# Cross-attention start-up overlap (query hand-off, second half of the value projection, spread copy) and a rebalanced schedule of deferred expert steps

A Trainium2 kernel in raw Bass, reviewed for correctness before it was run.

## The reference

~~~python
import numpy as np
import jax
import jax.numpy as jnp
def _softmax(x, axis=-1):
    return jax.nn.softmax(x, axis=axis)
def _gelu(x):
    return jax.nn.gelu(x, approximate=True)
def _silu(x):
    return jax.nn.silu(x)
def _sigmoid(x):
    return jax.nn.sigmoid(x)
def _layernorm(x, axis=-1, eps=1e-05):
    m = jnp.mean(x, axis=axis, keepdims=True)
    v = jnp.var(x, axis=axis, keepdims=True)
    return (x - m) / jnp.sqrt(v + eps)
def _scatter_add(tgt, idx, src, axis=0):
    return tgt.at[idx].add(src)
def _segment_sum(src, seg, n):
    return jax.ops.segment_sum(src, seg, n)
kernel_name = 'mk_decoder_postln_d1_seqx_r2_c605c0'
def setup_inputs(seed: int=0):
    np.random.seed(seed)
    _w = jnp.asarray
    def _rec_inputs():
        import jax
        import jax.numpy as jnp
        _rk = jax.random.key(seed)
        x = 4.136e-05 + 0.9999 * jax.random.normal(jax.random.fold_in(_rk, 1), (8, 512, 512), jnp.float32)
        _lenS = 512 - jax.random.randint(jax.random.fold_in(_rk, 7), (8,), 0, max(1, 512 // 4) + 1, jnp.int32)
        _lenS2 = 120 - jax.random.randint(jax.random.fold_in(_rk, 8), (8,), 0, max(1, 120 // 4) + 1, jnp.int32)
        _ctx_1024P = jax.random.normal(jax.random.fold_in(_rk, 11), (8, 16, 512), jnp.float32)
        _ctx_1024c = jax.random.dirichlet(jax.random.fold_in(_rk, 511), 0.3 * jnp.ones((16,), jnp.float32), (8, 120))
        _ctx_1024t = jnp.einsum('bsk,bkd->bsd', _ctx_1024c, _ctx_1024P)
        _ctx_1024t = _ctx_1024t * jax.lax.rsqrt(jnp.mean(jnp.square(_ctx_1024t)) + 1e-12) * 0.953939
        ctx_1024 = 7.22013e-05 + 1.00017 * (_ctx_1024t + 0.3 * jax.random.normal(jax.random.fold_in(_rk, 611), (8, 120, 512), jnp.float32))
        return (x, ctx_1024)
    x, ctx_1024 = _rec_inputs()
    def _L0_attn_setup():
        import jax, jax.numpy as jnp
        import numpy as np
        B, N, D = (4, 1024, 512)
        H = 16
        HD = D // H
        SCALE = 1.0 / HD
        NEG = -10000.0
        THETA = 10000.0
        def _rope(t):
            d, n = (t.shape[-1], t.shape[-2])
            inv_freq = 1.0 / THETA ** (jnp.arange(0, d, 2, dtype=jnp.float32) / d)
            ang = jnp.arange(n, dtype=jnp.float32)[:, None] * inv_freq[None, :]
            cos = jnp.repeat(jnp.cos(ang), 2, axis=-1)
            sin = jnp.repeat(jnp.sin(ang), 2, axis=-1)
            x1, x2 = (t[..., ::2], t[..., 1::2])
            rot = jnp.stack([-x2, x1], axis=-1).reshape(t.shape)
            return t * cos + rot * sin
        key = jax.random.key(seed)
        ks = jax.random.split(key, 6)
        s = (1.0 / D) ** 0.5
        return {'x': jax.random.normal(ks[0], (B, N, D), jnp.float32), 'Wq': jax.random.normal(ks[1], (D, D), jnp.float32) * s, 'Wk': jax.random.normal(ks[2], (D, D), jnp.float32) * s, 'Wv': jax.random.normal(ks[3], (D, D), jnp.float32) * s, 'Wo': jax.random.normal(ks[4], (D, D), jnp.float32) * s, 'bo': jnp.zeros((D,), jnp.float32)}
    _L0_attn_all = _L0_attn_setup()
    _L0_attn_in = {k: v for k, v in _L0_attn_all.items() if k in ('Wq', 'Wk', 'Wv', 'Wo', 'bo')}
    del _L0_attn_all
    def _L0_xattn_setup():
        import jax, jax.numpy as jnp
        import numpy as np
        B, L_Q, L_KV, D, H = (4, 1024, 1024, 512, 16)
        key = jax.random.key(seed)
        ks = jax.random.split(key, 11)
        s = 0.02
        return {'kv': jax.random.normal(ks[0], (B, L_KV, D), dtype=jnp.float32), 'q': jax.random.normal(ks[1], (B, L_Q, D), dtype=jnp.float32), 'Wq': jax.random.normal(ks[2], (D, D), dtype=jnp.float32) * s, 'bq': jnp.zeros((D,), dtype=jnp.float32), 'Wk': jax.random.normal(ks[3], (D, D), dtype=jnp.float32) * s, 'bk': jnp.zeros((D,), dtype=jnp.float32), 'Wv': jax.random.normal(ks[4], (D, D), dtype=jnp.float32) * s, 'bv': jnp.zeros((D,), dtype=jnp.float32), 'Wo': jax.random.normal(ks[5], (D, D), dtype=jnp.float32) * s, 'bo': jnp.zeros((D,), dtype=jnp.float32)}
    _L0_xattn_all = _L0_xattn_setup()
    _L0_xattn_in = {k: v for k, v in _L0_xattn_all.items() if k in ('Wq', 'bq', 'Wk', 'bk', 'Wv', 'bv', 'Wo', 'bo')}
    del _L0_xattn_all
    def _L0_ffn_setup():
        import jax, jax.numpy as jnp
        import numpy as np
        HID = 512
        INTER = 2048
        RDIM = 128
        HEADS = 4
        NUM_EXPERTS = 8192
        NUM_KEYS = 128
        TOPK = 8
        B, T = (2, 1024)
        key = jax.random.key(seed)
        ks = jax.random.split(key, 8)
        s = lambda fan_in: 1.0 / np.sqrt(fan_in)
        return {'hidden_states': jax.random.normal(ks[0], (B, T, HID), jnp.float32), 'Wq': jax.random.normal(ks[1], (HEADS * RDIM, HID), jnp.float32) * s(HID), 'keys': jax.random.normal(ks[2], (HEADS, NUM_KEYS, 2, RDIM // 2), jnp.float32) * s(RDIM // 2), 'down_embed': jax.random.normal(ks[3], (NUM_EXPERTS, HID), jnp.float32) * 0.02, 'up_embed': jax.random.normal(ks[4], (NUM_EXPERTS, HID), jnp.float32) * 0.02, 'Wg': jax.random.normal(ks[5], (INTER, HID), jnp.float32) * s(HID), 'Wu': jax.random.normal(ks[6], (INTER, HID), jnp.float32) * s(HID), 'Wd': jax.random.normal(ks[7], (HID, INTER), jnp.float32) * s(INTER)}
    _L0_ffn_all = _L0_ffn_setup()
    _L0_ffn_in = {k: v for k, v in _L0_ffn_all.items() if k in ('Wq', 'keys', 'down_embed', 'up_embed', 'Wg', 'Wu', 'Wd')}
    del _L0_ffn_all
    return {'x': x, 'ctx_1024': ctx_1024, 'L0_attn_Wq': _L0_attn_in['Wq'], 'L0_attn_Wk': _L0_attn_in['Wk'], 'L0_attn_Wv': _L0_attn_in['Wv'], 'L0_attn_Wo': _L0_attn_in['Wo'], 'L0_attn_bo': _L0_attn_in['bo'], 'L0_xattn_Wq': _L0_xattn_in['Wq'], 'L0_xattn_bq': _L0_xattn_in['bq'], 'L0_xattn_Wk': _L0_xattn_in['Wk'], 'L0_xattn_bk': _L0_xattn_in['bk'], 'L0_xattn_Wv': _L0_xattn_in['Wv'], 'L0_xattn_bv': _L0_xattn_in['bv'], 'L0_xattn_Wo': _L0_xattn_in['Wo'], 'L0_xattn_bo': _L0_xattn_in['bo'], 'L0_ffn_Wq': _L0_ffn_in['Wq'], 'L0_ffn_keys': _L0_ffn_in['keys'], 'L0_ffn_down_embed': _L0_ffn_in['down_embed'], 'L0_ffn_up_embed': _L0_ffn_in['up_embed'], 'L0_ffn_Wg': _L0_ffn_in['Wg'], 'L0_ffn_Wu': _L0_ffn_in['Wu'], 'L0_ffn_Wd': _L0_ffn_in['Wd']}
def reference(x, ctx_1024, L0_attn_Wq, L0_attn_Wk, L0_attn_Wv, L0_attn_Wo, L0_attn_bo, L0_xattn_Wq, L0_xattn_bq, L0_xattn_Wk, L0_xattn_bk, L0_xattn_Wv, L0_xattn_bv, L0_xattn_Wo, L0_xattn_bo, L0_ffn_Wq, L0_ffn_keys, L0_ffn_down_embed, L0_ffn_up_embed, L0_ffn_Wg, L0_ffn_Wu, L0_ffn_Wd):
    import jax
    import jax.numpy as jnp
    def _L0_attn_ref(x, Wq, Wk, Wv, Wo, bo):
        import jax, jax.numpy as jnp
        import numpy as np
        B, N, D = (4, 1024, 512)
        H = 16
        HD = D // H
        SCALE = 1.0 / HD
        NEG = -10000.0
        THETA = 10000.0
        def _rope(t):
            d, n = (t.shape[-1], t.shape[-2])
            inv_freq = 1.0 / THETA ** (jnp.arange(0, d, 2, dtype=jnp.float32) / d)
            ang = jnp.arange(n, dtype=jnp.float32)[:, None] * inv_freq[None, :]
            cos = jnp.repeat(jnp.cos(ang), 2, axis=-1)
            sin = jnp.repeat(jnp.sin(ang), 2, axis=-1)
            x1, x2 = (t[..., ::2], t[..., 1::2])
            rot = jnp.stack([-x2, x1], axis=-1).reshape(t.shape)
            return t * cos + rot * sin
        b, n, _ = x.shape
        q = (x @ Wq.T).reshape(b, n, H, HD).transpose(0, 2, 1, 3)
        k = (x @ Wk.T).reshape(b, n, H, HD).transpose(0, 2, 1, 3)
        v = (x @ Wv.T).reshape(b, n, H, HD).transpose(0, 2, 1, 3)
        q = _rope(q)
        k = _rope(k)
        i = jnp.arange(n)
        add_mask = jnp.where(i[:, None] >= i[None, :], 0.0, NEG).astype(x.dtype)
        scores = jnp.einsum('bhqd,bhkd->bhqk', q, k) * SCALE + add_mask
        attn = jax.nn.softmax(scores, axis=-1)
        out = jnp.einsum('bhqk,bhkd->bhqd', attn, v)
        out = out.transpose(0, 2, 1, 3).reshape(b, n, H * HD)
        return out @ Wo.T + bo
    def _L0_xattn_ref(kv, q, Wq, bq, Wk, bk, Wv, bv, Wo, bo):
        import jax, jax.numpy as jnp
        import numpy as np
        B, L_Q, L_KV, D, H = (4, 1024, 1024, 512, 16)
        Bb, Lkv, Dm = kv.shape
        Lq = q.shape[1]
        hd = Dm // H
        scale = hd ** (-0.5)
        qh = (q @ Wq.T + bq).reshape(Bb, Lq, H, hd).transpose(0, 2, 1, 3)
        kh = (kv @ Wk.T + bk).reshape(Bb, Lkv, H, hd).transpose(0, 2, 1, 3)
        vh = (kv @ Wv.T + bv).reshape(Bb, Lkv, H, hd).transpose(0, 2, 1, 3)
        scores = jnp.einsum('bhqd,bhkd->bhqk', qh, kh) * scale
        mask = jnp.arange(Lkv)[None, :] <= jnp.arange(Lq)[:, None]
        scores = jnp.where(mask[None, None], scores, -jnp.inf)
        attn = jax.nn.softmax(scores, axis=-1)
        out = jnp.einsum('bhqk,bhkd->bhqd', attn, vh)
        out = out.transpose(0, 2, 1, 3).reshape(Bb, Lq, Dm)
        return out @ Wo.T + bo
    def _L0_ffn_ref(hidden_states, Wq, keys, down_embed, up_embed, Wg, Wu, Wd):
        import jax, jax.numpy as jnp
        import numpy as np
        HID = 512
        INTER = 2048
        RDIM = 128
        HEADS = 4
        NUM_EXPERTS = 8192
        NUM_KEYS = 128
        TOPK = 8
        B, T = (2, 1024)
        b, t, _ = hidden_states.shape
        q = hidden_states @ Wq.T
        q = q.reshape(b, t, 2, HEADS, RDIM // 2)
        q = jnp.transpose(q, (2, 0, 1, 3, 4))
        sim = jnp.einsum('pbthn,hkpn->pbthk', q, keys)
        sx, ix = jax.lax.top_k(sim[0], TOPK)
        sy, iy = jax.lax.top_k(sim[1], TOPK)
        all_scores = (sx[..., :, None] + sy[..., None, :]).reshape(b, t, HEADS, TOPK * TOPK)
        all_indices = (ix[..., :, None] * NUM_KEYS + iy[..., None, :]).reshape(b, t, HEADS, TOPK * TOPK)
        scores, pk = jax.lax.top_k(all_scores, TOPK)
        indices = jnp.take_along_axis(all_indices, pk, axis=-1)
        down = down_embed[indices]
        up = up_embed[indices]
        w = jnp.einsum('btd,bthkd->bthk', hidden_states, down)
        w = jax.nn.silu(w) * jax.nn.softmax(scores, axis=-1)
        experts_states = jnp.einsum('bthk,bthkd->btd', w, up)
        mlp = jax.nn.silu(hidden_states @ Wg.T) * (hidden_states @ Wu.T) @ Wd.T
        return mlp + experts_states
    x = _layernorm(x + _L0_attn_ref(x, L0_attn_Wq, L0_attn_Wk, L0_attn_Wv, L0_attn_Wo, L0_attn_bo), axis=-1)
    x = _layernorm(x + _L0_xattn_ref(ctx_1024, x, L0_xattn_Wq, L0_xattn_bq, L0_xattn_Wk, L0_xattn_bk, L0_xattn_Wv, L0_xattn_bv, L0_xattn_Wo, L0_xattn_bo), axis=-1)
    x = _layernorm(x + _L0_ffn_ref(x, L0_ffn_Wq, L0_ffn_keys, L0_ffn_down_embed, L0_ffn_up_embed, L0_ffn_Wg, L0_ffn_Wu, L0_ffn_Wd), axis=-1)
    return x
_drawn_inputs = setup_inputs
def setup_inputs(seed=0):
    import zlib
    import numpy as np
    out = dict(_drawn_inputs(seed))
    spreads = {'L0_attn_bo': (0.0, 0.1),
     'L0_xattn_bq': (0.0, 0.8),
     'L0_xattn_bk': (0.0, 0.8),
     'L0_xattn_bv': (0.0, 0.1),
     'L0_xattn_bo': (0.0, 0.1)}
    factors = {'L0_attn_Wq': 2.709,
     'L0_xattn_Wq': 6.244,
     'L0_xattn_Wk': 6.147,
     'L0_ffn_Wq': 8.0,
     'L0_ffn_keys': 8.0,
     'L0_ffn_down_embed': 6.229,
     'L0_ffn_up_embed': 6.534}
    for name, (base, spread) in spreads.items():
        noise = np.random.default_rng([zlib.crc32(name.encode()), seed]).standard_normal(out[name].shape)
        drawn = base * np.exp(spread * noise) if base else spread * noise
        out[name] = jnp.asarray(drawn.astype(out[name].dtype))
    for name, factor in factors.items():
        out[name] = (out[name] * factor).astype(out[name].dtype)
    return out
~~~

## The kernel before

This version passed the check below.

Parts that the change does not touch are left out, as marked.

~~~python
from contextlib import ExitStack
import numpy as np
import concourse.bass as bass
from concourse import mybir
from concourse.alu_op_type import AluOpType as ALU
F32 = mybir.dt.float32
F16 = mybir.dt.float16
BF16 = mybir.dt.bfloat16
I32 = mybir.dt.int32
U32 = mybir.dt.uint32
ACT = mybir.ActivationFunctionType
AX = mybir.AxisListType
P = 128
B = 8
N = 512
D = 512
TT = N // P
CC = D // P
H = 16
HD = D // H
LKV = 120
EPS = 1e-5
SELF_SCALE = 1.0 / HD
CROSS_SCALE = float(HD) ** -0.5
CAUSAL_ADD = -10000.0
HUGE = 2.0 ** 60
PAIRS = H // 2
SELF_UNITS = TT * PAIRS
CROSS_UNITS = TT * 2
UNITS = SELF_UNITS + CROSS_UNITS
EH = 4
KEYS = 128
TOPK = 8
EXPERTS = 8192
SEL = EH * TOPK
EROW = 2 * D
LAST = EXPERTS - 1
INTER = 2048
CHUNKS = INTER // P
PIECE = 1024
RING = 6
W_Q, W_K, W_V, W_O, W_K2, W_Q2, W_V2, W_O2, W_FQ = range(0, 18, 2)
W_MLP = 18
PIECES = W_MLP + 3 * (CHUNKS // 2)
assert PIECES % RING == 0
LAPS = PIECES // RING
SLOTS = 16
GATHERS = TT * SEL
EUNITS = TT * EH
STEPS = 2 * TOPK + 2
AHEAD = 2
NOW_UNITS = 8
NOW_STEPS = NOW_UNITS * STEPS
NOW = NOW_UNITS * TOPK
MLP_STEPS = [12] * 2 + [13] * 8 + [10, 6]
assert len(MLP_STEPS) == CHUNKS - TT and sum(MLP_STEPS) == NOW_STEPS
ROTATIONS = 2 * CC
PLACES = ([9]
          + [3] * 4 + [4] * 4 + [2]
          + [0, 2, 2, 2, 2, 2, 0, 0]
          + [1, 0, 1, 5, 0, 0, 1, 1]
          + [1, 1, 2, 5, 1, 1, 2, 2]
          + [2, 3, 3, 7, 1, 1, 3, 4]
          + [10, 12, 10]
          + [1, 2, 2, 1, 5, 1, 3, 0])
START, FIRST_ROTATION = 0, 1
BESIDE_V = FIRST_ROTATION + ROTATIONS
FIRST_SELF = BESIDE_V + 1
BESIDE_OUT = FIRST_SELF + SELF_UNITS
BESIDE_NORM, BESIDE_Q2 = BESIDE_OUT + 1, BESIDE_OUT + 2
FIRST_CROSS = BESIDE_Q2 + 1
assert len(PLACES) == FIRST_CROSS + CROSS_UNITS and sum(PLACES) == (EUNITS - NOW_UNITS) * STEPS
assert PLACES[START] <= TOPK + 1
SELF_END = SELF_UNITS + 6
def deferred_steps(place):
    first = NOW_STEPS + sum(PLACES[:place])
    return range(first, first + PLACES[place])
def cross_tile(i):
    return (i + 1) % TT
def mlp_steps(k):
    first = sum(MLP_STEPS[:k - TT])
    return range(first, first + MLP_STEPS[k - TT])
def rows_left(steps):
    unit, s = divmod(steps, STEPS)
    return unit * TOPK + max(0, s - TOPK - 2) // 2 * 2
def deferred_rows(place):
    before = NOW_STEPS + sum(PLACES[:place])
    after = before + PLACES[place]
    return range(min(GATHERS, rows_left(before) + SLOTS), min(GATHERS, rows_left(after) + SLOTS))
def at(b, per_batch, k):
    return b * per_batch + k
def earlier(b):
    return not (isinstance(b, int) and b == 0)
def decoder_layer(nc, x_tok, x_feat, ctx_feat, pieces, keys, table, rows, cols, consts, out, NB=B):
    with ExitStack() as ctx:
        def sb(name, shape, dt=F32):
            return ctx.enter_context(nc.sbuf_tensor(name, shape, dt))
        def ps(name, shape):
            return ctx.enter_context(nc.psum_tensor(name, shape, F32))
        def sem(name):
            return ctx.enter_context(nc.semaphore(name))
# ... lines 102 to 108 left out
        identb = sb("identb", [P, P], BF16)
        maskb = sb("maskb", [P, LKV], BF16)
        keysT = sb("keysT", [P, 2, 2, KEYS])
        bo_all = sb("bo_all", [P, D])
        bo2_all = sb("bo2_all", [P, D])
        bv2_all = sb("bv2_all", [P, D])
        last_down = sb("last_down", [P, D])
        last_up = sb("last_up", [P, D])
# ... lines 117 to 121 left out
        actT = sb("actT", [P, CC, N])
        ctxT = sb("ctxT", [P, CC, LKV])
        qT = sb("qT", [P, CC, N])
        kT = sb("kT", [P, CC, N])
# ... lines 126 to 130 left out
        qk0 = pT[:, 0]
        k2T = sb("k2T", [P, CC, LKV])
        v2 = sb("v2", [P, D])
        rinvs = sb("rinvs", [P, D])
        attnT = sb("attnT", [P, CC, P])
# ... lines 136 to 177 left out
        S = [ps("S0", [P, 2, 512]), ps("S1", [P, 2, 512])]
        T = ps("T", [P, 2, 512])
        O = ps("O", [P, 512])
        M = ps("M", [P, 512])
# ... lines 182 to 187 left out
        EARLY, LATE = slice(0, N - P), slice(N - P, N)
        CROSS_EARLY, CROSS_LATE = slice(P, N), slice(0, P)
# ... lines 190 to 211 left out
        NCONST = 15
        @block.sync
        def _(sp):
# ... lines 215 to 228 left out
            def batch(b):
# ... lines 230 to 235 left out
                if earlier(b):
                    sp.wait_ge(kv2_done, at(b, 2, 0))
                sp.dma_start(ctxT[:, :, :], ctx_feat[b]).then_inc(ctx_in, 16)
                for k in range(RING):
# ... lines 240 to 252 left out
                load(W_V2 + 1)
                sp.wait_ge(kv2_done, at(b, 2, 1))
                load(W_O2)
                load(W_O2 + 1)
                for h in range(2):
                    sp.wait_ge(q2_done, at(b, CC, 2 * h + 2))
                    load(W_FQ + h)
                sp.wait_ge(kv2_done, at(b, 2, 2))
                load(W_MLP)
                load(W_MLP + 1)
# ... lines 263 to 280 left out
        def _(pe):
# ... lines 282 to 395 left out
            def project_k2(b):
                pe.wait_ge(ctx_in, at(b, 16, 16))
                pe.wait_ge(pt_ready, at(b, 2 * UNITS, 2 * SELF_UNITS - 1))
                for j in range(CC):
                    last = by_feature(b, T[:, 0, j * LKV:(j + 1) * LKV], W_K2, j, ctxT)
                last.then_inc(kv2_done, 1)
            def project_v2(b, h):
                if h == 0:
                    pe.wait_ge(pt_ready, at(b, 2 * UNITS, 2 * SELF_UNITS))
                last = by_token_half(b, T[0:LKV, 1], W_V2, ctxT, h)
                if h == 1:
                    last.then_inc(kv2_done, 1)
            def by_feature_split(b, dst, piece, j, rhs, columns):
                w = weights(b, piece + j // 2)
                for c in range(CC):
                    last = mm(dst[:, columns], lhsT=w[:, c, (j % 2) * P:(j % 2 + 1) * P], rhs=rhs[:, c, columns],
                              start=(c == 0), stop=(c == CC - 1))
                return last
            def project_q2_early(b, j):
                if j == 0:
                    pe.wait_ge(xt_ready, at(b, 8, TT - 1))
                if j == 2:
                    pe.wait_ge(p_ready, at(b, UNITS, SELF_UNITS))
                by_feature_split(b, accs[j], W_Q2, j, actT, EARLY)
            def project_q2_late(b, j):
                if j == 0:
                    pe.wait_ge(xt_ready, at(b, 8, TT))
                by_feature_split(b, accs[j], W_Q2, j, actT, LATE).then_inc(q2_done, 1)
            def cross_scores(b, v):
                t, g = cross_tile(v // 2), v % 2
                if v == 0:
                    pe.wait_ge(q2_ready, at(b, CC, CC))
                    pe.wait_ge(k2_ready, at(b, 1, 1))
                if v >= 2:
                    pe.wait_ge(p_ready, at(b, UNITS, SELF_UNITS + v - 1))
                for c in range(CC):
                    for hh in range(2):
                        r = 64 * g + 32 * hh
                        last = mm(S[v % 2][:, hh, c * LKV:(c + 1) * LKV], lhsT=qT[r:r + 32, c, t * P:(t + 1) * P],
                                  rhs=k2T[r:r + 32, c, :], start=True, stop=(t > 0))
                        if t == 0:
                            last = mm(S[v % 2][:, hh, c * LKV:(c + 1) * LKV], lhsT=identb[:, :], rhs=maskb[:, :],
                                      start=False, stop=True)
                last.then_inc(s_done, 1)
            def cross_turn(b, v):
                u = SELF_UNITS + v
                pe.wait_ge(p_ready, at(b, UNITS, u + 1))
                for hh in range(2):
                    if v == 0:
                        pe.wait_ge(k2_ready if hh == 0 else v2_ready, at(b, 1, 1))
                    else:
                        pe.wait_ge(pt_ready, at(b, 2 * UNITS, 2 * (u - 1) + hh + 1))
                    for c in range(CC):
                        last = nc.tensor.transpose(T[0:LKV, hh, c * P:(c + 1) * P],
                                                   prob[:, v % 2, hh, c * LKV:(c + 1) * LKV], identf[:, :])
                    last.then_inc(t_done, 1)
            def cross_values(b, v):
                g = v % 2
                u = SELF_UNITS + v
                if g == 0:
                    pe.wait_ge(attn_ready, at(b, 8, TT + v // 2))
                for hh in range(2):
                    pe.wait_ge(pt_ready, at(b, 2 * UNITS, 2 * u + hh + 1))
                    r = 64 * g + 32 * hh
                    for c in range(CC):
                        h = 4 * c + 2 * g + hh
                        last = mm(O[r:r + HD, c * P:(c + 1) * P], lhsT=v2[0:LKV, h * HD:(h + 1) * HD],
                                  rhs=pT[0:LKV, v % 2, hh, c * P:(c + 1) * P], start=True, stop=True)
                last.then_inc(pv_done, 1)
            def project_fq_early(b, j):
# ... lines 466 to 503 left out
            def batch(b):
# ... lines 505 to 515 left out
                for u in range(SELF_END):
                    tile, stage = divmod(u - PAIRS, PAIRS)
                    if u < SELF_UNITS:
                        self_scores(b, u)
                    if u in (1, 2):
                        project_v(b, 2, u - 1)
                    if u in (4, 5):
                        project_v(b, 3, u - 4)
                    if u == SELF_UNITS:
                        self_values(b, u - 2)
                    if 1 <= u <= SELF_UNITS:
                        self_turn(b, u - 1)
                    if stage == 1 and tile >= 0:
                        spread_sums(b, tile)
                    if 2 <= u <= SELF_UNITS + 1 and u != SELF_UNITS:
                        self_values(b, u - 2)
                    if u == SELF_UNITS + 2:
                        project_k2(b)
                    if stage == 3 and tile >= 0:
                        project_out(b, tile)
                    if stage == 6 and tile >= 0:
                        turn_norm(b, tile)
                for j in range(CC):
                    project_q2_early(b, j)
                turn_norm(b, TT - 1)
                project_v2(b, 0)
                for j in range(CC):
                    project_q2_late(b, j)
                project_v2(b, 1)
                for v in range(CROSS_UNITS + 3):
                    if v < CROSS_UNITS:
                        cross_scores(b, v)
                    if v == CROSS_UNITS:
                        cross_values(b, v - 2)
                    if 1 <= v <= CROSS_UNITS:
                        cross_turn(b, v - 1)
                    if v >= 3 and v % 2 == 1:
                        spread_sums(b, TT + v // 2 - 1)
                    if 2 <= v <= CROSS_UNITS + 1 and v != CROSS_UNITS:
                        cross_values(b, v - 2)
                    if v >= 4 and v % 2 == 0:
                        project_out(b, TT + v // 2 - 2)
                for t in range(TT - 1):
                    turn_norm(b, TT + t)
                for j in range(CC):
                    project_fq_early(b, j)
                turn_norm(b, 2 * TT - 1)
                for j in range(CC):
                    project_fq_late(b, j)
                for t in range(TT):
                    similarities(b, t)
                for k in range(CHUNKS):
                    gate_up(b, k)
                    if k >= 1:
                        down(b, k - 1)
            pe.wait_ge(const_ready, 1)
            batch(0)
            with pe.Fori(1, NB) as b:
                batch(b)
            down(NB - 1, CHUNKS - 1)
        @block.scalar
        def _(act):
# ... lines 578 to 606 left out
            def cross_exp(b, v):
                t, g = divmod(v, 2)
                act.wait_ge(nmax_ready, at(b, UNITS, SELF_UNITS + v + 1))
                for hh in range(2):
                    for c in range(CC):
                        h = 4 * c + 2 * g + hh
                        last = nc.scalar.activation(prob[:, v % 2, hh, c * LKV:(c + 1) * LKV],
                                                    S[v % 2][:, hh, c * LKV:(c + 1) * LKV], ACT.Exp,
                                                    bias=nmax[:, v % 2, hh * CC + c:hh * CC + c + 1],
                                                    accum_out=rsum[:, t % 2, h:h + 1])
                last.then_inc(p_ready, 1)
            def take_v(b, t):
                act.wait_ge(proj_done, at(b, 12, 9 + t))
                copy(vtok[:, t, :], v_bank(t)).then_inc(v_ready, 1)
            def take_spread(b, n):
                act.wait_ge(spread_done, at(b, 8, n + 1))
                copy(rinvs[:, :], spread_bank(n)).then_inc(spread_ready, 1)
# ... lines 624 to 628 left out
            def batch(b, first):
                for i in range(8):
# ... lines 631 to 634 left out
                    copy(qk0[:, i % 2, :], T[:, i % 2], scale=SELF_SCALE if i < 4 else 1.0).then_inc(qk0_ready, 1)
                    if not first and i >= 1:
                        expert_silus(b - 1, deferred_steps(i - 1))
                take_v(b, 0)
                if not first:
                    for place in (BESIDE_V - 2, BESIDE_V - 1, BESIDE_V):
                        expert_silus(b - 1, deferred_steps(place))
                take_v(b, 1)
                for u in range(SELF_END):
                    if 1 <= u <= SELF_UNITS:
                        take_turned(b, u - 1, P, ((u - 1) // PAIRS + 1) * P)
                    if u < SELF_UNITS:
                        self_exp(b, u)
                    if u in (2, 5):
                        take_v(b, 2 + u // 5)
                    tile, stage = divmod(u - PAIRS, PAIRS)
                    if stage == 1 and tile >= 0:
                        take_spread(b, tile)
                    if u < SELF_UNITS and not first:
                        expert_silus(b - 1, deferred_steps(FIRST_SELF + u))
                    if u == SELF_UNITS + 2:
                        act.wait_ge(kv2_done, at(b, 2, 1))
                        for j in range(CC):
                            last = copy(k2T[:, j, :], T[:, 0, j * LKV:(j + 1) * LKV], bias=bcols[:, 1, j:j + 1])
                        last.then_inc(k2_ready, 1)
                        if not first:
                            expert_silus(b - 1, deferred_steps(BESIDE_OUT))
                    if stage == 6 and tile >= 0:
                        take_norm(b, tile)
                if not first:
                    expert_silus(b - 1, deferred_steps(BESIDE_NORM))
                    expert_silus(b - 1, deferred_steps(BESIDE_Q2))
                take_norm(b, TT - 1)
                for j in range(CC):
                    act.wait_ge(q2_done, at(b, CC, j + 1))
                    copy(qT[:, j, :], accs[j], bias=bq_scaled[:, j:j + 1], scale=CROSS_SCALE).then_inc(q2_ready, 1)
                for v in range(CROSS_UNITS + 2):
                    if 1 <= v <= CROSS_UNITS:
                        take_turned(b, SELF_UNITS + v - 1, LKV, CC * P)
                    if v < CROSS_UNITS:
                        cross_exp(b, v)
                    if v >= 3 and v % 2 == 1:
                        take_spread(b, TT + v // 2 - 1)
                    if v < CROSS_UNITS and not first:
                        expert_silus(b - 1, deferred_steps(FIRST_CROSS + v))
                for t in range(TT):
                    take_norm(b, TT + t)
                for j in range(CC):
                    act.wait_ge(qf_done, at(b, CC, j + 1))
                    copy(kT[:, j, :], fq_banks[j]).then_inc(qf_ready, 1)
                for t in range(TT):
                    act.wait_ge(sim_done, at(b, TT, t + 1))
                    copy(vp[:, t * 1024:(t + 1) * 1024].rearrange("p (j k) -> p j k", j=2), S[t % 2][:, :, :]).then_inc(sim_ready, 1)
                for k in range(CHUNKS):
                    act.wait_ge(gu_done, at(b, CHUNKS, k + 1))
                    if k >= 2:
                        act.wait_ge(hid_ready, at(b, CHUNKS, k - 1))
                    nc.scalar.activation(gate[k % 2], gu_banks[k % 2][0], ACT.Silu).then_inc(gate_ready, 1)
                    if k == TT - 1:
                        act.wait_ge(shifted_ready, at(b, TT, TT))
                        nc.scalar.activation(expo[:, :, :, :], expo[:, :, :, :], ACT.Exp).then_inc(expo_ready, 1)
                    if k >= TT:
                        expert_silus(b, mlp_steps(k))
            act.wait_ge(const_ready, 1)
            batch(0, True)
            with act.Fori(1, NB) as b:
                batch(b, False)
            for q in range(NOW_UNITS, EUNITS):
                expert_silu(NB - 1, q)
        @block.vector
        def _(dve):
            count = [0]
            def link(ins):
                mark(ins)
                dve.wait_ge(dve_chain, count[0])
            def mark(ins):
                count[0] += 1
                ins.then_inc(dve_chain, 1)
            def clear_links():
                dve.sem_clear(dve_chain)
                count[0] = 0
            v = nc.vector
            bc = lambda ap, axis, shape: ap.unsqueeze(axis).to_broadcast(shape)
            def rope(b, i):
                dve.wait_ge(rot_done, at(b, 8, i + 1))
                v.tensor_tensor(rot[i % 2], rot_banks[i % 2], sin[:, :], ALU.mult).then_inc(rot_used, 1)
                dst = (qT if i < 4 else kT)[:, i % 4, :]
                dve.wait_ge(cosq_ready, at(b, 8, i + 1))
                dve.wait_ge(rot_used, at(b, 8, i + 1))
                v.tensor_tensor(dst, dst, rot[i % 2], ALU.add).then_inc(rope_ready, 1)
            def self_max(b, u):
                width = (u // PAIRS + 1) * P
                dve.wait_ge(s_done, at(b, UNITS, u + 1))
                v.tensor_reduce(out=nmax[:, u % 2, 0:2], in_=S[u % 2][:, :, 0:width], axis=AX.X, op=ALU.max,
                                negate=True).then_inc(nmax_ready, 1)
            def cross_max(b, w):
                dve.wait_ge(s_done, at(b, UNITS, SELF_UNITS + w + 1))
                v.tensor_reduce(out=nmax[:, w % 2, 0:8].rearrange("p (h c) -> p h c", h=2),
                                in_=S[w % 2][:, :, 0:CC * LKV].rearrange("p h (c k) -> p h c k", c=CC), axis=AX.X,
                                op=ALU.max, negate=True).then_inc(nmax_ready, 1)
            def invert_sums(b, n):
                dve.wait_ge(p_ready, at(b, UNITS, PAIRS * (n + 1) if n < TT else SELF_UNITS + 2 * (n - TT + 1)))
                link(v.reciprocal(rinv[:, :], rsum[:, n % 2, :]))
                v.tensor_copy(rinvs[:, :].rearrange("p (h d) -> p h d", h=H),
                              bc(rinv[:, :], 2, [P, H, HD])).then_inc(rinv_ready, 1)
            def divide(b, n):
                dve.wait_ge(pv_done, at(b, UNITS, PAIRS * (n + 1) if n < TT else SELF_UNITS + 2 * (n - TT + 1)))
                dve.wait_ge(spread_ready, at(b, 8, n + 1))
                v.tensor_tensor(attnT[:, :, :].rearrange("p c k -> p (c k)"), O[:, :], rinvs[:, :],
                                ALU.mult).then_inc(attn_ready, 1)
# ... lines 745 to 747 left out
            def norm_scale(n):
                mark(v.tensor_scalar(vhalf[:, 0:n], mv[:, 0:n, 1], -0.5, -0.5 * EPS, ALU.mult, ALU.add))
                link(v.tensor_scalar(veps[:, 0:n], mv[:, 0:n, 1], EPS, None, ALU.add))
                link(v.tensor_scalar(rstd[:, 0:n].bitcast(I32), veps[:, 0:n].bitcast(I32), -0.5, float(0x5F3759DF),
                                     ALU.mult, ALU.add))
                for _ in range(3):
                    if n == 1:
# ... lines 755 to 759 left out
                    link(v.scalar_tensor_tensor(out=rstd[:, 0:n], in0=rtmp[:, 0:n], scalar=1.5, in1=rstd[:, 0:n],
                                                op0=ALU.add, op1=ALU.mult))
            def norm_apply(src, dst, slot):
                return v.tensor_scalar(dst, src, mv[:, slot, 0:1], rstd[:, slot:slot + 1], ALU.subtract, ALU.mult)
            def residual_sum(b, n):
                t = n if n < TT else cross_tile(n - TT)
                dst = xres[:, t, :] if n < TT else x2[:, t, :]
                dve.wait_ge(xb_ready if n < TT else xb2_ready, at(b, TT, t + 1))
                dve.wait_ge(oproj_done, at(b, 8, n + 1))
                v.tensor_tensor(dst, M[:, :], xres[:, t, :], ALU.add).then_inc(y_ready, 1)
                dve.wait_ge(y_ready, at(b, 8, n + 1))
                norm_stats(dst, 0)
            def residual_norm(b, n):
# ... lines 773 to 775 left out
            def route(b, t):
                dve.wait_ge(sim_ready, at(b, TT, t + 1))
                link(v.tensor_tensor_reduce(out=rinvs[:, :], in0=x2[:, t, :], in1=last_down[:, :],
                                            scale=1.0, scalar=0.0, op0=ALU.mult, op1=ALU.add,
                                            accum_out=last_dot[:, t:t + 1]))
                for half in range(2):
# ... lines 782 to 807 left out
                link(v.scalar_tensor_tensor(out=idxf[:, t, :], in0=picked[:, 0, :], scalar=float(KEYS), in1=picked[:, 1, :],
                                            op0=ALU.mult, op1=ALU.add))
                v.tensor_copy(idx[:, t, :], idxf[:, t, :]).then_inc(idx_ready, 1)
            def route_weights(b):
                mark(v.tensor_scalar(invalid[:, :, :], idxf[:, :, :], float(LAST), None, ALU.is_ge))
                link(v.tensor_scalar(valid[:, :, :], idxf[:, :, :], float(LAST), None, ALU.is_lt))
                mark(v.tensor_tensor(wlast[:, :, :], invalid[:, :, :], bc(last_dot[:, :], 2, [P, TT, SEL]), ALU.mult))
                dve.wait_ge(expo_ready, at(b, 1, 1))
                flat = expo[:, :, :, :].rearrange("p t h k -> p (t h) k")
                link(v.tensor_reduce(out=esum[:, :, :].rearrange("p t h -> p (t h)"), in_=flat, axis=AX.X, op=ALU.add))
                link(v.reciprocal(einv[:, :, :], esum[:, :, :]))
                link(v.tensor_tensor(soft[:, :, :].rearrange("p t (h k) -> p (t h) k", k=TOPK), flat,
                                     bc(einv[:, :, :].rearrange("p t h -> p (t h)"), 2, [P, TT * EH, TOPK]), ALU.mult))
            def dot(b, q, e):
                t = q // EH
                g = q * TOPK + e
                e += q % EH * TOPK
                dve.wait_ge(row_in[g % SLOTS], at(b, 16 * (GATHERS // SLOTS), 16 * (g // SLOTS + 1)))
                return v.tensor_tensor_reduce(out=rowsG[:, g % SLOTS, 0:D], in0=rowsG[:, g % SLOTS, 0:D],
                                              in1=x2[:, t, :], scale=1.0, scalar=0.0, op0=ALU.mult, op1=ALU.add,
                                              accum_out=dots[:, t, e:e + 1])
            def expert_step(b, n):
# ... lines 830 to 836 left out
                elif s == TOPK - AHEAD:
                    link(v.tensor_tensor(act_in[:, t, part], dots[:, t, part], valid[:, t, part], ALU.mult))
                    v.tensor_tensor(act_in[:, t, part], act_in[:, t, part], wlast[:, t, part],
                                    ALU.add).then_inc(act_in_ready, 1)
                elif s <= TOPK:
                    if q + 1 < EUNITS:
                        dot(b, q + 1, s - TOPK + AHEAD - 1)
                elif s == TOPK + 1:
                    dve.wait_ge(silu_ready, at(b, EUNITS, q + 1))
                    if q < NOW_UNITS:
                        link(v.tensor_tensor(gall[:, t, part], act_out[:, t, part], soft[:, t, part], ALU.mult))
                    else:
                        mark(v.tensor_tensor(gall[:, t, part], act_in[:, t, part], soft[:, t, part], ALU.mult))
                        link(v.tensor_scalar(act_out[:, t, part], act_out[:, t, part], 1.0, None, ALU.add))
                        link(v.reciprocal(act_out[:, t, part], act_out[:, t, part]))
                        link(v.tensor_tensor(gall[:, t, part], gall[:, t, part], act_out[:, t, part], ALU.mult))
                    link(v.tensor_tensor(gvalid[:, t, part], gall[:, t, part], valid[:, t, part], ALU.mult))
                    mark(v.tensor_tensor(glast[:, t, part], gall[:, t, part], gvalid[:, t, part], ALU.subtract))
                else:
# ... lines 856 to 859 left out
                    if e == 0 and q < NOW_UNITS:
                        base = x2[:, t, :]
                        if earlier(b):
                            dve.wait_ge(out_done[t], at(b, 16, 0))
                    if e % 2 == 0 and e > 0:
                        dve.wait_ge(rows_used, at(b, GATHERS // 2, g // 2))
                    ins = v.scalar_tensor_tensor(out=y3[:, t, :], in0=rowsG[:, g % SLOTS, D:EROW],
                                                 scalar=gvalid[:, t, e:e + 1], in1=base, op0=ALU.mult, op1=ALU.add)
                    if e % 2 == 0:
                        link(ins)
                    else:
                        ins.then_inc(rows_used, 1)
            def finish(b):
                link(v.tensor_reduce(out=glsum[:, :], in_=glast[:, :, :], axis=AX.X, op=ALU.add))
                dve.wait_ge(rows_used, at(b, GATHERS // 2, GATHERS // 2))
                for t in range(TT):
                    link(v.scalar_tensor_tensor(out=y3[:, t, :], in0=last_up[:, :], scalar=glsum[:, t:t + 1],
                                                in1=y3[:, t, :], op0=ALU.mult, op1=ALU.add))
                    norm_stats(y3[:, t, :], t)
                norm_scale(TT)
                for t in range(TT):
                    norm_apply(y3[:, t, :], y3[:, t, :], t).then_inc(out_ready, 1)
            def deferred(b, place):
                for n in deferred_steps(place):
                    expert_step(b - 1, n)
            def add_mlp(b):
                dve.wait_ge(down_done, at(b, CHUNKS, CHUNKS))
                dve.wait_ge(rows_used, at(b, GATHERS // 2, NOW // 2))
                for t in range(TT):
                    begun = t * EH < NOW_UNITS
                    if not begun and earlier(b):
                        dve.wait_ge(out_done[t], at(b, 16, 0))
                    v.tensor_tensor(y3[:, t, :], y3[:, t, :] if begun else x2[:, t, :], accs[t],
                                    ALU.add).then_inc(acc_taken, 1)
                dve.wait_ge(acc_taken, at(b, TT, TT))
            def hidden(b, k):
                dve.wait_ge(gate_ready, at(b, CHUNKS, k + 1))
                if k >= 2:
                    dve.wait_ge(down_done, at(b, CHUNKS, k - 1))
                v.tensor_tensor(hid[k % 2], gate[k % 2], gu_banks[k % 2][1], ALU.mult).then_inc(hid_ready, 1)
            def batch(b, first):
                if not first:
                    deferred(b, START)
                    add_mlp(b - 1)
                for i in range(ROTATIONS):
                    rope(b, i)
                    if not first:
                        deferred(b, FIRST_ROTATION + i)
                if not first:
                    deferred(b, BESIDE_V)
                for u in range(SELF_END):
                    tile, stage = divmod(u - PAIRS, PAIRS)
                    if stage == 4 and tile >= 0:
                        residual_sum(b, tile)
                    if u < SELF_UNITS:
                        self_max(b, u)
                    if stage == 0 and tile >= 0:
                        invert_sums(b, tile)
                    if stage == 1 and tile >= 0:
                        divide(b, tile)
                    if stage == 5 and tile >= 0:
                        residual_norm(b, tile)
                    if u < SELF_UNITS and not first:
                        deferred(b, FIRST_SELF + u)
                    if u == SELF_UNITS + 2 and not first:
                        deferred(b, BESIDE_OUT)
                if not first:
                    deferred(b, BESIDE_NORM)
                    deferred(b, BESIDE_Q2)
                dve.wait_ge(kv2_done, at(b, 2, 2))
                v.tensor_tensor(v2[0:LKV, :], T[0:LKV, 1], bv2_all[0:LKV, :], ALU.add).then_inc(v2_ready, 1)
                for w in range(CROSS_UNITS + 5):
                    if w >= 5 and w % 2 == 1:
                        residual_sum(b, TT + w // 2 - 2)
                    if w < CROSS_UNITS:
                        cross_max(b, w)
                    if w >= 2 and w % 2 == 0 and w // 2 - 1 < TT:
                        invert_sums(b, TT + w // 2 - 1)
                    if w >= 3 and w % 2 == 1 and w // 2 - 1 < TT:
                        divide(b, TT + w // 2 - 1)
                    if w >= 6 and w % 2 == 0:
                        residual_norm(b, TT + w // 2 - 3)
                    if w < CROSS_UNITS and not first:
                        deferred(b, FIRST_CROSS + w)
                if not first:
                    finish(b - 1)
                for k in range(CHUNKS):
                    if k < TT:
                        route(b, k)
                    if k == TT:
                        for e in range(AHEAD):
                            dot(b, 0, e)
                        route_weights(b)
                    if k >= TT:
                        for n in mlp_steps(k):
                            expert_step(b, n)
                    hidden(b, k)
                clear_links()
            dve.wait_ge(const_in, 16 * NCONST)
            link(v.tensor_copy(identh[:, :], identf[:, :]))
            link(v.tensor_copy(maskh[:, :], vp[:, 0:128]))
            link(v.tensor_scalar(identb[:, :], identf[:, :], HUGE, None, ALU.mult))
            link(v.tensor_copy(maskb[:, :], vp[:, 128:128 + LKV]))
            v.tensor_scalar(bq_scaled[:, :], bcols[:, 0, :], CROSS_SCALE, None, ALU.mult).then_inc(const_ready, 1)
            clear_links()
            batch(0, True)
            with dve.Fori(1, NB) as b:
                batch(b, False)
            deferred(NB, START)
            add_mlp(NB - 1)
            for place in range(FIRST_ROTATION, len(PLACES)):
                deferred(NB, place)
            finish(NB - 1)
        @block.gpsimd
        def _(pool):
# ... lines 975 to 986 left out
            def store(b, t):
                pool.wait_ge(out_ready, at(b, TT, t + 1))
                pool.sem_inc(pool_gate, 1)
                pool.dma_start(out[b, t], y3[:, t, :]).then_inc(out_done[t], 16)
            def deferred(b, place):
                for n in deferred_rows(place):
                    gather(b - 1, n)
            def batch(b, first):
                pool.wait_ge(x_in, at(b, 16, 16))
                for t in range(TT):
                    g.tensor_tensor(xres[:, t, :], xres[:, t, :], bo_all[:, :], ALU.add).then_inc(xb_ready, 1)
                for i in range(ROTATIONS):
                    pool.wait_ge(qk0_ready, at(b, 8, i + 1))
# ... lines 1000 to 1003 left out
                    g.tensor_tensor((qT if i < 4 else kT)[:, i % 4, :], qk0[:, i % 2, :], cos[:, :],
                                    ALU.mult).then_inc(cosq_ready, 1)
                    if not first:
                        deferred(b, i)
                if not first:
                    for place in range(BESIDE_V - 1, FIRST_CROSS):
                        deferred(b, place)
                for t in range(TT):
                    pool.wait_ge(xt_done, at(b, 8, t + 1))
                    g.tensor_tensor(xres[:, t, :], xres[:, t, :], bo2_all[:, :], ALU.add).then_inc(xb2_ready, 1)
                if not first:
                    for place in range(FIRST_CROSS, len(PLACES)):
                        deferred(b, place)
                    for t in range(TT):
                        store(b - 1, t)
# ... lines 1019 to 1026 left out
            for place in range(len(PLACES)):
                deferred(NB, place)
            for t in range(TT):
                store(NB - 1, t)
# ... lines 1031 to 1034 left out
def _constants():
# ... lines 1036 to 1045 left out
    c[:, 1280:1408] = np.where(i[None, :] > i[:, None], CAUSAL_ADD, 0.0)
    c[:, 1408:1408 + LKV] = np.where(i[None, :LKV] > i[:, None], -HUGE, 0.0)
    c[:, 1536:1544] = np.arange(TOPK)
    return c
def kernel(**inputs):
# ... lines 1051 to 1072 left out
    args = [nc.dram_tensor(k, v.shape, mybir.dt.from_np(v.dtype), kind="ExternalInput").ap() for k, v in arrays.items()]
    out = nc.dram_tensor("out_dram", (B, TT, P, D), F32, kind="ExternalOutput").ap()
# ... lines 1075 to 1078 left out
~~~

## The change

The change shortens the bubble between the query projection and the first cross-attention units. The first score unit now starts on each 128-feature chunk of `qT` as ScalarE delivers it, and the second half of the context value projection moves behind the first two score units. ScalarE takes the spread sums before the next exponential. VectorE runs its deferred expert steps ahead of `divide`, where it would otherwise wait, and `PLACES` is rebalanced to match the new gaps.

~~~diff
--- before.py
+++ after.py
@@ -55,15 +55,15 @@
 MLP_STEPS = [12] * 2 + [13] * 8 + [10, 6]
 assert len(MLP_STEPS) == CHUNKS - TT and sum(MLP_STEPS) == NOW_STEPS
 ROTATIONS = 2 * CC
 PLACES = ([9]
-          + [3] * 4 + [4] * 4 + [2]
-          + [0, 2, 2, 2, 2, 2, 0, 0]
-          + [1, 0, 1, 5, 0, 0, 1, 1]
-          + [1, 1, 2, 5, 1, 1, 2, 2]
-          + [2, 3, 3, 7, 1, 1, 3, 4]
-          + [10, 12, 10]
-          + [1, 2, 2, 1, 5, 1, 3, 0])
+          + [3] * 2 + [4] * 6 + [2]
+          + [0, 2, 2, 2, 2, 2, 1, 1]
+          + [1, 1, 1, 5, 0, 0, 1, 1]
+          + [1, 2, 2, 5, 0, 0, 2, 2]
+          + [2, 3, 3, 7, 0, 0, 3, 3]
+          + [9, 11, 8]
+          + [1, 2, 2, 2, 5, 2, 3, 1])
 START, FIRST_ROTATION = 0, 1
 BESIDE_V = FIRST_ROTATION + ROTATIONS
 FIRST_SELF = BESIDE_V + 1
 BESIDE_OUT = FIRST_SELF + SELF_UNITS
@@ -423,13 +423,16 @@
                 by_feature_split(b, accs[j], W_Q2, j, actT, LATE).then_inc(q2_done, 1)
             def cross_scores(b, v):
                 t, g = cross_tile(v // 2), v % 2
                 if v == 0:
-                    pe.wait_ge(q2_ready, at(b, CC, CC))
                     pe.wait_ge(k2_ready, at(b, 1, 1))
                 if v >= 2:
                     pe.wait_ge(p_ready, at(b, UNITS, SELF_UNITS + v - 1))
                 for c in range(CC):
+                    if v == 0:
+                        pe.wait_ge(q2_ready, at(b, CC, c + 1))
+                    if v == 1 and c == 0:
+                        pe.wait_ge(q2_ready, at(b, CC, CC))
                     for hh in range(2):
                         r = 64 * g + 32 * hh
                         last = mm(S[v % 2][:, hh, c * LKV:(c + 1) * LKV], lhsT=qT[r:r + 32, c, t * P:(t + 1) * P],
                                   rhs=k2T[r:r + 32, c, :], start=True, stop=(t > 0))
@@ -540,12 +543,13 @@
                 turn_norm(b, TT - 1)
                 project_v2(b, 0)
                 for j in range(CC):
                     project_q2_late(b, j)
-                project_v2(b, 1)
                 for v in range(CROSS_UNITS + 3):
                     if v < CROSS_UNITS:
                         cross_scores(b, v)
+                    if v == 1:
+                        project_v2(b, 1)
                     if v == CROSS_UNITS:
                         cross_values(b, v - 2)
                     if 1 <= v <= CROSS_UNITS:
                         cross_turn(b, v - 1)
@@ -670,12 +674,12 @@
                     copy(qT[:, j, :], accs[j], bias=bq_scaled[:, j:j + 1], scale=CROSS_SCALE).then_inc(q2_ready, 1)
                 for v in range(CROSS_UNITS + 2):
                     if 1 <= v <= CROSS_UNITS:
                         take_turned(b, SELF_UNITS + v - 1, LKV, CC * P)
+                    if v >= 3 and v % 2 == 1:
+                        take_spread(b, TT + v // 2 - 1)
                     if v < CROSS_UNITS:
                         cross_exp(b, v)
-                    if v >= 3 and v % 2 == 1:
-                        take_spread(b, TT + v // 2 - 1)
                     if v < CROSS_UNITS and not first:
                         expert_silus(b - 1, deferred_steps(FIRST_CROSS + v))
                 for t in range(TT):
                     take_norm(b, TT + t)
@@ -914,33 +918,38 @@
                     if u < SELF_UNITS:
                         self_max(b, u)
                     if stage == 0 and tile >= 0:
                         invert_sums(b, tile)
+                    if u < SELF_UNITS and not first and stage == 1:
+                        deferred(b, FIRST_SELF + u)
                     if stage == 1 and tile >= 0:
                         divide(b, tile)
                     if stage == 5 and tile >= 0:
                         residual_norm(b, tile)
-                    if u < SELF_UNITS and not first:
+                    if u < SELF_UNITS and not first and stage != 1:
                         deferred(b, FIRST_SELF + u)
                     if u == SELF_UNITS + 2 and not first:
                         deferred(b, BESIDE_OUT)
                 if not first:
                     deferred(b, BESIDE_NORM)
                     deferred(b, BESIDE_Q2)
-                dve.wait_ge(kv2_done, at(b, 2, 2))
-                v.tensor_tensor(v2[0:LKV, :], T[0:LKV, 1], bv2_all[0:LKV, :], ALU.add).then_inc(v2_ready, 1)
                 for w in range(CROSS_UNITS + 5):
                     if w >= 5 and w % 2 == 1:
                         residual_sum(b, TT + w // 2 - 2)
                     if w < CROSS_UNITS:
                         cross_max(b, w)
+                    if w == 1:
+                        dve.wait_ge(kv2_done, at(b, 2, 2))
+                        v.tensor_tensor(v2[0:LKV, :], T[0:LKV, 1], bv2_all[0:LKV, :], ALU.add).then_inc(v2_ready, 1)
                     if w >= 2 and w % 2 == 0 and w // 2 - 1 < TT:
                         invert_sums(b, TT + w // 2 - 1)
+                    if w < CROSS_UNITS and w % 2 == 1 and not first:
+                        deferred(b, FIRST_CROSS + w)
                     if w >= 3 and w % 2 == 1 and w // 2 - 1 < TT:
                         divide(b, TT + w // 2 - 1)
                     if w >= 6 and w % 2 == 0:
                         residual_norm(b, TT + w // 2 - 3)
-                    if w < CROSS_UNITS and not first:
+                    if w < CROSS_UNITS and w % 2 == 0 and not first:
                         deferred(b, FIRST_CROSS + w)
                 if not first:
                     finish(b - 1)
                 for k in range(CHUNKS):
~~~

## The check

The check is the build for the chip, then a run in the instruction-level simulator with its race detector on. The run must end, and the outputs must be finite and agree with the reference within bounds. The ways it can end:

A. it passes
B. a data race: two accesses to the same memory (SBUF, PSUM or DRAM) that nothing orders, a PSUM bank conflict among them
C. a semaphore race: a wait that different increments can meet, or an increment or clear that is not ordered with a wait and can change what the wait sees
D. deadlock or hang: instructions wait on each other for ever, whether the build finds the cycle, the simulator stops, or the run times out
E. NaN or inf turns up in an output or on the way
F. wrong values: finite, but they differ from the reference by more than the check allows
G. a read of memory that was never written or still holds another tile's data, or an access out of bounds
H. the build refuses the kernel: no space, an operand or instruction that the hardware rules do not allow, or a check of the builder such as low-precision accumulation
I. the chip stops the program with an error

## The review, before the run

**`PLACES`.** The new groups sum to 9+32+12+10+14+21+28+18 = 144, which is (16−8)·18. There are 1+9+32+3+8 = 53 entries, equal to `FIRST_CROSS + CROSS_UNITS`. START stays at 9, within `TOPK + 1`. VectorE, ScalarE and the Pool gathers all derive their ranges from this list, so their counts stay matched. The last gathers need units 12 and 13 to have left, which happens by offset 107 in BESIDE_NORM, before Pool reaches its `xt_done` waits. Safe.

**Deferred steps before `divide`.** At self stage 1, VectorE may wait for `silu_ready`. ScalarE reaches that silu before this tile's `take_spread`, which needs only `invert_sums` from stage 0 and PE's `spread_sums`. Neither needs this `divide`. The `stage == 1` and `stage != 1` branches cover every `u` once. In the cross loop the odd and even `w` branches do the same. The expert steps shown do not touch `rinvs` or O. No cycle found.

**`take_spread` before `cross_exp`.** At v=3 it needs `spread_sums(TT)`, which follows `cross_turn(2)` and so needs exp(2). It does not need exp(3). The same holds at v=5, 7 and 9. Safe.

**`project_v2(b, 1)` moved.** It writes T bank 1 before `cross_turn(b, 0)`. That turn's hh=1 half waits for `v2_ready`, which VectorE now gives at w=1 after `kv2_done` reaches 2. PE's projection waits on nothing VectorE does later. SP's `load(W_MLP)` still waits for the same count, so ring slots 0 and 1 are not refilled early. `kv2_done` still gets two increments per batch. Safe.

**`cross_scores(b, 0)` and the S banks.** This place deserves the least trust. The definition of `accs` is among the omitted lines, but the visible code nearly fixes it.
- During `project_q2_*`, T[:,0] holds k2, and during `project_q2_late` T[:,1] holds half of v2.
- M may still be read by `residual_sum(b, 3)`, and `project_q2_early` does not wait for `y_ready`.
- The guard at `j == 2`, `p_ready >= SELF_UNITS`, fits `accs[2]` and `accs[3]` in S[1], which unit 31 used.
- That leaves `accs[0] = S[0][:,0]` and `accs[1] = S[0][:,1]`.

The old code waited `q2_ready >= CC` before any score matmul. That wait protected two things: `qT` being written, and all four accumulator banks having been read by ScalarE.

The new wait, `pe.wait_ge(q2_ready, at(b, CC, c + 1))`, covers only the first. At c=0 it asks for one increment, so only `copy(qT[:, 0, :], accs[0], ...)` is known to be finished. The hh loop then writes both `S[0][:, 0, 0:120]` and `S[0][:, 1, 0:120]`. The second is `accs[1]`, which ScalarE reads in its j=1 copy, and that copy's completion is `q2_ready` = 2.

No other edge supplies the order. `k2_ready` was signalled earlier on ScalarE, and `q2_done` runs from PE to ScalarE. The v=1 wait comes too late and is already implied by c=3 of v=0. From c=1 on, both S[0] banks are free, and S[1] is safe at v=1.

PE's write and ScalarE's read of columns 0–119 of S[0] bank 1 are therefore unordered, in batch 0 already. The Trainium skill's PSUM page says a TensorE write and a ScalarE access to one bank and quadrant need ordering, and that the hardware neither arbitrates nor stalls.

In likely timing the j=1 copy ends while PE is still on the later projections, so values could come out right. A detector that goes by ordering should still report it. At c=0 the safe threshold would be 2.

**Numerics, shapes, uninitialised reads.** `qT` chunk c is written before it is read. The v=0 and v=1 units use tile 1, so no mask group is involved. No dtype or shape changed.

Chances: A 0.13, B 0.79, C 0.02, D 0.02, E 0.005, F 0.02, G 0.005, H 0.005, I 0.005.

Forecast: B

## The result

The version failed with a data race.

~~~text
PsumBankConflict: PSUM bank conflict (core 0): Activation READ(S0) and the earlier PE WRITE(S0) both use PSUM bank 1, partitions 0-31, and nothing orders them: the earlier instruction is PE instruction #686 and engine Activation is only synchronized with PE instructions through #676. Two engines may not access one 2048-byte PSUM bank within the same 32-partition quadrant at the same time, reads included and whether or not their bytes overlap (here partitions 0-127 on PE and 0-127 on Activation): the bank is one single-ported RAM per partition and the hardware does not arbitrate. On trn2 the NEFF runs to completion and NRT reports TRAINIUM_NC_ERROR_TYPE_PSUM_COLLISION (NRT_EXEC_COMPLETED_WITH_ERR, code 1004), a colliding read can return corrupted data and a colliding Activation or DVE write is mostly dropped; measured for every pairing of a PE write, an Activation read or write and a DVE read or write in one block, clean across quadrants and across banks. Order the two with a semaphore wait, or put them on different banks. (neuron-cc's scheduler fences such pairs, in a pass concourse does not run; Tile serializes the accesses to each PSUM bank.)
Prior Instruction I-1221 :  PE Matmult out=[dt.float32@S0_set+512:[[1024, 128], [1, 120]]] in=[dt.float32@k2T_set+15360:[[480, 32], [1, 120]], dt.float32@qT_set+65664:[[2048, 32], [1, 128]]] start_tensor_calc=True stop_tensor_calc=True tile_size=(32, 128) tile_position=(32, 0) 
Current Instruction I-4259 : ACT Activation wait:S[q2_done]>=2 out=[dt.float32@qT_set+512:[[2048, 128], [1, 512]]] in=[dt.float32@S0_set+512:[[1024, 128], [1, 512]], dt.float32@bq_scaled_set+1:[[4, 128], [1, 1]], 0.1767766952966369, 0] func=ActivationFunctionType.Identity  update:S[q2_ready]++1
~~~

## The repair

A later version passed the same check. Against the failing version:

~~~diff
--- before.py
+++ after.py
@@ -423,19 +423,19 @@
                 by_feature_split(b, accs[j], W_Q2, j, actT, LATE).then_inc(q2_done, 1)
             def cross_scores(b, v):
                 t, g = cross_tile(v // 2), v % 2
                 if v == 0:
                     pe.wait_ge(k2_ready, at(b, 1, 1))
                 if v >= 2:
                     pe.wait_ge(p_ready, at(b, UNITS, SELF_UNITS + v - 1))
                 for c in range(CC):
                     if v == 0:
-                        pe.wait_ge(q2_ready, at(b, CC, c + 1))
+                        pe.wait_ge(q2_ready, at(b, CC, max(2, c + 1)))
                     if v == 1 and c == 0:
                         pe.wait_ge(q2_ready, at(b, CC, CC))
                     for hh in range(2):
                         r = 64 * g + 32 * hh
                         last = mm(S[v % 2][:, hh, c * LKV:(c + 1) * LKV], lhsT=qT[r:r + 32, c, t * P:(t + 1) * P],
                                   rhs=k2T[r:r + 32, c, :], start=True, stop=(t > 0))
                         if t == 0:
                             last = mm(S[v % 2][:, hh, c * LKV:(c + 1) * LKV], lhsT=identb[:, :], rhs=maskb[:, :],
                                       start=False, stop=True)
~~~

## Why

**The fault.** The change removed `pe.wait_ge(q2_ready, at(b, CC, CC))` from the `v == 0` branch of `cross_scores`. It put `pe.wait_ge(q2_ready, at(b, CC, c + 1))` inside the loop over `c`. The old wait ordered two things: the writes of `qT` by ScalarE, and ScalarE's reads of the accumulator banks that the scores then overwrite. The new wait orders the first in full but the second only in part: at `c = 0` it covers ScalarE's read of one accumulator bank, while the scores write two.

**The two instructions.** The PE matmul writes `S0_set+512`, 120 columns. That is `S[0][:, 1, 0:120]`.
- The `k2T` operand starts at 15360 = 32 · 480, so partition 32 and chunk 0.
- The `qT` operand starts at 65664 = 32 · 2048 + 128, so partition 32, chunk 0, token column 128, which is tile 1.
- Hence this is `v = 0`, `c = 0`, `hh = 1`, with `cross_tile(0) = 1`.

The Activation reads `S0_set+512`, writes `qT_set+512` and takes its bias from `bq_scaled_set+1`. It is the `j = 1` copy of `accs[1]`. So `accs[1]` is the second bank of S0. Its wait is `q2_done >= 2`. In a loop trip with `b >= 1`, `at(b, CC, 2)` would be at least 6, so this is batch 0.

**The numbers in the message.** The `j = 1` copy is ordered after the PE matmul that raises `q2_done` to 2, the last one of `project_q2_late(b, 1)`. After it PE issues 4 matmuls for `j = 2`, 4 for `j = 3`, then the scores for `c = 0`, `hh = 0` and `c = 0`, `hh = 1`. That makes 10, which matches #676 to #686.

**The missing edge.** At `c = 0`, PE needs only `q2_ready` 1, the completion of the `j = 0` copy. That frees bank 0 of S0, used at `hh = 0`. The `hh = 1` matmul goes straight on to bank 1, whose reader raises `q2_ready` to 2. ScalarE's wait on `q2_done` does not cover PE's later score matmul. Nothing orders the pair in either direction. From `c = 1` on, the wait asks for at least 2, so only one matmul per batch is exposed.

**The repair.** `pe.wait_ge(q2_ready, at(b, CC, max(2, c + 1)))` gives thresholds 2, 2, 3, 4. Before the first score, both the `j = 0` and `j = 1` copies have completed, so both S0 banks have been read. Chunk `c` of `qT` is still complete before use. This is a cure: the missing order now exists in every batch. It keeps part of the overlap, since chunks 2 and 3 may still be on their way when the scores start.

This is the only line that differs, and the repaired version passed. So the new `PLACES`, the move of `project_v2(b, 1)`, the earlier `take_spread` and the reordered deferred steps did not cause the failure. The `v == 1` wait for `CC` is already implied by `c = 3` of `v = 0`.

**Not settled.** The message calls the PE write the earlier one, but it does not give the two time spans or say whether the read saw score values. If the write did land first, `qT[:, 1, 0:120]` would hold copied scores in place of queries. Whether the output check would have caught that was not run.

## On a chip

Yes, it could do harm on a chip. The Trainium skill's page "PSUM — Partial Sum Buffer" reports that a TensorE write and a ScalarE read of one bank and quadrant at the same time raise `PSUM_COLLISION`, end with status 1004 and mostly return wrong data to the reader. By the code, even without overlap in time a PE write that lands first destroys 120 columns of `accs[1]` before they are copied; this kernel's failing version was not run on a chip.

## The review in hindsight

The forecast and the place were right. The deciding step was the sentence that the old wait "protected two things: `qT` being written, and all four accumulator banks having been read by ScalarE". Following the `hh` loop at `c = 0` then showed a write into a bank whose reader signals only the second increment. With the definition of `accs` left out, the review rebuilt the mapping from the `j == 2` guard and from the banks in use. The tool's operands confirm `accs[1]` as the second bank of S0, and the repair uses the threshold 2 that the review named.

One sentence is weak: "In likely timing the j=1 copy ends while PE is still on the later projections". No timing was worked out for it, and the message lists the PE write as the earlier of the two, which points the other way. The verdict did not rest on that sentence.

## What to carry to other kernels

When one wait for a full count is split into per-chunk waits, list everything the old wait ordered: data becoming ready, and also buffers becoming free. Check each new threshold against every PSUM bank the next instructions write, because an inner loop may touch a bank whose last reader signals a later increment. For a consumer that writes over the producer's accumulators, where both needs count on one semaphore, the threshold must be at least the larger of the two, as in `max(2, c + 1)`.
